# A change to a kernel

A Trainium2 kernel in raw Bass. Each change is traced through the code before it is run; then its result is given, and at the end why.

## The inputs

From the reference program:

~~~python
kernel_name = 'mk_seq_postln_d1_jaxref_r4_6ea101'
~~~

The reference program's inputs, by name, type and shape:

~~~text
L0_attn_u: float32 [1, 4096, 512]
L0_attn_W_in: float32 [512, 2320]
L0_attn_conv_w: float32 [4, 1280]
L0_attn_conv_b: float32 [1280]
L0_attn_dt_bias: float32 [16]
L0_attn_A_log: float32 [16]
L0_attn_D: float32 [16]
L0_attn_norm_scale: float32 [1024]
L0_attn_W_out: float32 [1024, 512]
L0_ffn_W_up: float32 [2048, 512]
L0_ffn_b_up: float32 [2048]
L0_ffn_W_down: float32 [256, 2048]
L0_ffn_b_down: float32 [256]
L0_ffn_W_q: float32 [1024, 256]
L0_ffn_keys: float32 [8, 64, 2, 64]
L0_ffn_down_embed: float32 [4096, 256]
L0_ffn_up_embed: float32 [4096, 512]
~~~

## The kernel

This version passes the check below. Parts that the changes do not touch are left out, as marked.

~~~python
from contextlib import ExitStack
import numpy as np
import concourse.bass as bass
from concourse import mybir
F32 = mybir.dt.float32
U32 = mybir.dt.uint32
ALU = mybir.AluOpType
ACT = mybir.ActivationFunctionType
AX = mybir.AxisListType
P = 128
T = 4096
D = 512
DI = 1024
NS = 128
NH = 16
HD = 64
TAPS = 4
CONV = DI + 2 * NS
DPROJ = 2 * DI + 2 * NS + NH
DC = 2048
DP = 256
EH = 8
TOP = 8
NK = 64
HALF = 64
NE = NK * NK
ROW = DP + D
NT = T // P
KD = D // P
KC = CONV // P
KX = DI // P
KU = DC // P
KP = DP // P
RING = 13
PICKS = EH * TOP
NG = 2 * EH
DTB = 8
EPS = 1e-5
BANK = 512
DIAGS = 3
FIRST_ODD = 3
GROUP = 4
STEPS = PICKS // GROUP
PE_ROWS = [k for k in range(PICKS) if k % GROUP == GROUP - 1 and k < PICKS - GROUP]
DVE_ROWS = [k for k in range(PICKS) if k not in PE_ROWS]
def build(nc, uT, u, W_in, W_out, W_upT, W_downT, W_q, keysT, embed, consts, iota8, conv_w, conv_b,
          dt_bias, A_log, D_cols, norm_cols, b_up, b_down, out):
    with ExitStack() as ctx:
        def sb(name, shape, dt=F32):
            return ctx.enter_context(nc.sbuf_tensor(name, shape, dt))
        def sem(name):
            return ctx.enter_context(nc.semaphore(name))
        w_in = sb("w_in", [P, KD, DPROJ])
        w_out = sb("w_out", [P, KX, D])
        w_up = sb("w_up", [P, KD, DC])
        w_down = sb("w_down", [P, KU, DP])
        w_key = sb("w_key", [P, KP, NG * NK])
        cst = sb("cst", [P, 4, P])
        ident, later, upto, ones = (cst[:, n, :] for n in range(4))
        diag_d = sb("diag_d", [P, KX, P])
        iota = sb("iota", [P, TOP])
# ... lines 62 to 80 left out
        xdt = sb("xdt", [P, DI])
        xdec = sb("xdec", [P, DI])
        state = sb("state", [P, DI])
        x1 = sb("x1", [P, D])
        st6 = sb("st6", [P, 6])
        mv = sb("mv", [P, 2])
        sm = sb("sm", [P, 8])
# ... lines 88 to 97 left out
        acc = sb("acc", [P, 2, D])
        dots = sb("dots", [P, PICKS])
        zp = sb("zp", [P, PICKS])
        coef = sb("coef", [P, PICKS])
        diag_c = sb("diag_c", [P, DIAGS, P])
        st6b = sb("st6b", [P, 6])
        mvb = sb("mvb", [P, 2])
        smb = sb("smb", [P, 2])
        uT_v = ut[:, :].rearrange("p (k c) -> p k c", k=KD)
        btok, cbm = bcb[:, 0, :], bcb[:, 1, :]
        y = xdt
        yT = xdec
        h1T = seg
        u_tok = zs[:, D:DI]
        x1T = zs[:, 0:D].rearrange("p (k c) -> p k c", k=KD)
        hT = zs[:, D + DP:DI].rearrange("p (k c) -> p k c", k=KP)
        allsc = xdt[:, 0:BANK].rearrange("p (n c) -> p n c", n=EH)
        hot = xdt[:, BANK:DI].rearrange("p (k c) -> p k c", k=PICKS)
        raised = ixy[:, 0, :].rearrange("p (n k) -> p n k", k=TOP)
        obuf = acc[:, 1, :]
        bank = [ctx.enter_context(nc.psum_tensor(f"bank{n}", [P, BANK], F32)) for n in range(8)]
        Z_BANKS, SEG_BANKS, XT_BANKS, MISC, YOFF_BANKS = (0, 2), (4, 1, 3, 0), (1, 3), 2, (4, 0)
        Y_BANKS, ST_BANKS, YT_BANKS, OP, XBC_BANKS = (6, 7), (1, 3), (2, 4), 0, (6, 7, 1)
        X1T, UP_BANKS, DOWN, HT, SIM_BANKS, SUM = 3, (2, 4, 0, 6), 7, 1, (6, 7), 5
        stage = ring[:, :, :].rearrange("p a b -> p (a b)")
        WQ_END = NG * DP + NG * NK
        wq_stage = stage[0:HALF, 0:NG * DP].rearrange("p (g c) -> p g c", g=NG)
        key_stage = stage[0:HALF, NG * DP:WQ_END].rearrange("p (g c) -> p g c", g=NG)
        u_stage = [stage[:, a:a + DTB * D].rearrange("p (t k c) -> p t k c", t=DTB, k=KD) for a in (WQ_END, 0)]
        w_small, wdt_in = sem("w_small"), sem("wdt_in")
        w_in_in, w_out_in, w_up_in, w_down_in, wq_in = (
            sem(n) for n in ("w_in_in", "w_out_in", "w_up_in", "w_down_in", "wq_in"))
        ublk_in, ut_in, utok_in = [sem("ublk_in0"), sem("ublk_in1")], sem("ut_in"), sem("utok_in")
        row_in = [sem(f"row_in{n}") for n in range(RING)]
        out_done = sem("out_done")
        zeroed, const_made, expa_made = sem("zeroed"), sem("const_made"), sem("expa_made")
        keyw_mm, keyw_out = sem("keyw_mm"), sem("keyw_out")
        dt_mm, dt_raw, dt_act, dt_dve = sem("dt_mm"), sem("dt_raw"), sem("dt_act"), sem("dt_dve")
        xbc_mm, z_mm, seg_mm, xT_mm, cb_mm, yoff_mm, y_mm, st_mm = (
            sem(n) for n in ("xbc_mm", "z_mm", "seg_mm", "xT_mm", "cb_mm", "yoff_mm", "y_mm", "st_mm"))
        yT_mm, op_mm, x1T_mm, h1_mm, hp_mm, hT_mm, sim_mm, row_pe = (
            sem(n) for n in ("yT_mm", "op_mm", "x1T_mm", "h1_mm", "hp_mm", "hT_mm", "sim_mm", "row_pe"))
        hist_ok, raw_ok, tap_ok, xc_ok, z_ok, am_ok, e_ok, dec_ok = (
            sem(n) for n in ("hist_ok", "raw_ok", "tap_ok", "xc_ok", "z_ok", "am_ok", "e_ok", "dec_ok"))
        yT_ok, sq_ok, rms_ok, ln_ok, x1T_ok, h1_ok, hT_ok, exp_ok, hcur_ok, coef_ok, diag_ok, ln2_ok, kept_ok = (
            sem(n) for n in ("yT_ok", "sq_ok", "rms_ok", "ln_ok", "x1T_ok", "h1_ok", "hT_ok", "exp_ok", "hcur_ok",
                             "coef_ok", "diag_ok", "ln2_ok", "kept_ok"))
        cur_ok, conv_ok, cbm_ok, xdt_ok, g_ok, xdec_ok, yoff_ok, y_half, y_ok, dcy_ok, st_ok, rr_ok, bn_ok, x1_ok, h_ok = (
            sem(n) for n in ("cur_ok", "conv_ok", "cbm_ok", "xdt_ok", "g_ok", "xdec_ok", "yoff_ok", "y_half", "y_ok",
                             "dcy_ok", "st_ok", "rr_ok", "bn_ok", "x1_ok", "h_ok"))
        top1_ok, top2_ok, hot_ok, pick_ok, ixy_ok, idx_ok, soft_ok, dot_ok, zp_ok, row_used, sum_ok, r2_ok, o_ok = (
            sem(n) for n in ("top1_ok", "top2_ok", "hot_ok", "pick_ok", "ixy_ok", "idx_ok", "soft_ok", "dot_ok",
                             "zp_ok", "row_used", "sum_ok", "r2_ok", "o_ok"))
        dve_fence, pool_fence, sp_fence = sem("dve_fence"), sem("pool_fence"), sem("sp_fence")
        block = ctx.enter_context(nc.Block())
        @block.sync
        def _(sp):
            def load_u_block(b):
                sp.dma_start(u_stage[b % 2], uT[b * DTB:(b + 1) * DTB].rearrange("t p (k c) -> p t k c", k=KD))\
                    .then_inc(ublk_in[b % 2], 16)
# ... lines 158 to 166 left out
            sp.wait_ge(y_ok, 2)
            sp.dma_start(u_tok, u[0]).then_inc(utok_in, 16)
            def load_ut(i):
                sp.wait_ge(z_mm, 2 * i)
                sp.sem_inc(sp_fence, 1)
                sp.dma_start(ut[:, :], uT[bass.ds(i, 1)].rearrange("t p c -> p (t c)")).then_inc(ut_in, 16)
            def load_u(i):
                sp.wait_ge(y_ok, 2 * i + 2)
                sp.sem_inc(sp_fence, 1)
                sp.dma_start(u_tok, u[bass.ds(i, 1)].rearrange("t p c -> p (t c)")).then_inc(utok_in, 16)
            def store(t):
                sp.wait_ge(o_ok, t + 1)
                sp.sem_inc(sp_fence, 1)
                sp.dma_start(out[bass.ds(t, 1)].rearrange("t p c -> p (t c)"), obuf).then_inc(out_done, 16)
# ... lines 181 to 194 left out
        def _(pool):
# ... lines 196 to 198 left out
            pool.memset(raw[:, :, 0:TAPS - 1], 0.0).then_inc(zeroed, 1)
            def gathers(t, half, first):
                pool.wait_ge(idx_ok, t + 1)
                pool.sem_inc(pool_fence, 1)
                for k in range(PICKS):
                    j, of = (k - RING, t) if k >= RING else (max(range(k, PICKS, RING)), t - 1)
                    if k >= RING or not first:
                        if j in PE_ROWS:
                            pool.wait_ge(row_pe, len(PE_ROWS) * of + PE_ROWS.index(j) + 1)
                        else:
                            pool.wait_ge(row_used, len(DVE_ROWS) * of + DVE_ROWS.index(j) + 1)
# ... lines 210 to 220 left out
        def _(pe):
# ... lines 222 to 240 left out
            pe.wait_ge(w_in_in, 16)
            def xbc_proj(i, first):
                pe.wait_ge(ut_in, 16 * i + 16)
                if not first:
                    pe.wait_ge(y_ok, 2 * i)
                    pe.wait_ge(st_ok, 2 * i - 1)
                for c in range(KC):
                    for k in range(KD):
                        m = pe.matmul(bank[XBC_BANKS[c // 4]][:, (c % 4) * P:(c % 4 + 1) * P],
                                      w_in[:, k, DI + c * P:DI + (c + 1) * P], uT_v[:, k, :],
                                      start=(k == 0), stop=(k == KD - 1))
                    if c in (3, 7, KC - 1):
                        m.then_inc(xbc_mm, 1)
            def lead(i, first, share):
                for b in range(2):
                    for k in range(KD):
# ... lines 257 to 287 left out
                share(8)
            def products(i, first, share):
                if first:
                    pe.wait_ge(const_made, KX)
# ... lines 292 to 314 left out
                share(11)
            def out_proj(i, first, share):
                pe.wait_ge(y_ok, 2 * i + 2)
                for c in range(KX):
# ... lines 319 to 324 left out
                for c in range(KX):
                    if c % 4 == 0:
                        pe.wait_ge(yT_ok, 2 * i + c // 4 + 1)
                    m = pe.matmul(bank[OP][:, :], yT[:, c * P:(c + 1) * P], w_out[:, c, :],
                                  start=(c == 0), stop=(c == KX - 1))
                    if c == KX // 2:
                        share(12)
                m.then_inc(op_mm, 1)
            def weighted(t, s):
                for k in PE_ROWS:
                    if k // GROUP == s:
                        n = PE_ROWS.index(k)
                        pe.wait_ge(diag_ok, len(PE_ROWS) * t + n + 1)
                        pe.matmul(bank[SUM][:, :], diag_c[:, n % DIAGS, :], ring[:, k % RING, DP:ROW],
                                  start=(n == 0), stop=(n == len(PE_ROWS) - 1)).then_inc(row_pe, 1)
            def tile(i, first, back, ahead):
                def share(s):
                    if back:
                        weighted(i - 1, s)
                if ahead:
                    xbc_proj(i + 1, False)
                share(0)
                pe.wait_ge(x1_ok, i + 1)
                pe.wait_ge(st_ok, 2 * i + 2)
                for k in range(KD):
                    m = pe.transpose(bank[X1T][:, k * P:(k + 1) * P], x1[:, k * P:(k + 1) * P], ident)
                m.then_inc(x1T_mm, 1)
                if first:
                    pe.wait_ge(w_up_in, 16)
                pe.wait_ge(x1T_ok, i + 1)
                for c in range(KU):
                    if c == 12 and ahead:
                        pe.wait_ge(tap_ok, KC * (i + 1) + 4)
                    for k in range(KD):
                        m = pe.matmul(bank[UP_BANKS[c // 4]][:, (c % 4) * P:(c % 4 + 1) * P],
                                      w_up[:, k, c * P:(c + 1) * P], x1T[:, k, :], start=(k == 0), stop=(k == KD - 1))
                    if c % 4 == 3:
                        m.then_inc(h1_mm, 1)
                    if c in (3, 7, 11):
                        share(c // 4 + 1)
                if first:
                    pe.wait_ge(w_down_in, 16)
                if ahead:
                    pe.wait_ge(tap_ok, KC * (i + 1) + 8)
                for c in range(KU):
                    if c % 4 == 0:
                        pe.wait_ge(h1_ok, KU * i + c + 4)
                    m = pe.matmul(bank[DOWN][:, 0:DP], h1T[:, c, :], w_down[:, c, :],
                                  start=(c == 0), stop=(c == KU - 1))
# ... lines 374 to 382 left out
                m.then_inc(hT_mm, 1)
                pe.wait_ge(hT_ok, i + 1)
                for b in range(2):
                    for c in range(KP):
# ... lines 387 to 412 left out
        def _(act):
# ... lines 414 to 438 left out
            def coefs(t, g):
                act.wait_ge(zp_ok, STEPS * t + g + 1)
                act.activation(coef[:, g * GROUP:(g + 1) * GROUP], zp[:, g * GROUP:(g + 1) * GROUP], ACT.Silu)\
                    .then_inc(coef_ok, 1)
                for k in PE_ROWS:
                    if k // GROUP == g:
                        act.wait_ge(coef_ok, STEPS * t + g + 1)
                        n = PE_ROWS.index(k)
                        if n >= DIAGS:
                            act.wait_ge(row_pe, len(PE_ROWS) * t + n - DIAGS + 1)
                        act.activation(diag_c[:, n % DIAGS, :], ident, ACT.Copy, scale=coef[:, k:k + 1])\
                            .then_inc(diag_ok, 1)
            def history(i):
                act.wait_ge(conv_ok, KC * 3 * i)
                act.activation(raw[:, :, 0:TAPS - 1], raw[:, :, P:P + TAPS - 1], ACT.Copy).then_inc(hist_ok, 1)
                act.wait_ge(hist_ok, i)
                act.wait_ge(y_mm, 2 * i)
            def inputs(i, b):
                n = min(4, KC - 4 * b)
                at = bank[XBC_BANKS[b]]
                act.wait_ge(xbc_mm, 3 * i + b + 1)
                act.activation(raw[:, 4 * b:4 * b + n, TAPS - 1:],
                               at[:, 0:n * P].rearrange("p (a c) -> p a c", a=n), ACT.Copy).then_inc(raw_ok, 1)
                for c in range(4 * b, 4 * b + n):
                    act.activation(xc[:, c, :], at[:, (c % 4) * P:(c % 4 + 1) * P], ACT.Identity,
                                   bias=cbias[:, c:c + 1], scale=taps[:, c, TAPS - 1:TAPS]).then_inc(tap_ok, 1)
            def conv_silu(i):
                act.wait_ge(conv_ok, KC * 3 * (i + 1))
                act.activation(xc[:, :, :], xc[:, :, :], ACT.Silu).then_inc(xc_ok, 1)
            def masked_steps(i, which, first):
                act.wait_ge(cur_ok, 2 * i + 2)
                if not first:
                    act.wait_ge(hp_mm, i)
                for hh in which:
                    m = act.activation(seg[:, hh, :], upto, ACT.Copy, scale=cur[:, 1, hh:hh + 1])
                    if hh % 4 == 3:
                        m.then_inc(am_ok, 1)
            def gates(i, first):
                for b in range(2):
                    act.wait_ge(z_mm, 2 * i + b + 1)
                    if b == 0 and not first:
                        act.wait_ge(sim_mm, i)
                    act.activation(zs[:, b * BANK:(b + 1) * BANK], bank[Z_BANKS[b]][:, :], ACT.Silu).then_inc(z_ok, 1)
            def decays(i, first):
                for b, at in enumerate(SEG_BANKS):
                    act.wait_ge(seg_mm, 4 * i + b + 1)
# ... lines 485 to 494 left out
            def turn_y(i):
                for b in range(2):
                    act.wait_ge(yT_mm, 2 * i + b + 1)
                    if b == 0:
                        act.wait_ge(st_mm, 2 * i + 2)
                    act.activation(yT[:, b * BANK:(b + 1) * BANK], bank[YT_BANKS[b]][:, :], ACT.Identity).then_inc(yT_ok, 1)
            def gated_squares(i):
                act.activation(y[:, :], y[:, :], ACT.Square, accum_out=sm[:, 0:1]).then_inc(sq_ok, 1)
            def gated_rms(i):
                act.wait_ge(sq_ok, i + 1)
                act.activation(sm[:, 1:2], sm[:, 0:1], ACT.Sqrt, scale=1.0 / DI, bias=epsc[:, :]).then_inc(rms_ok, 1)
            def deviation(i):
                act.wait_ge(bn_ok, 4 * i + 3)
                act.activation(sm[:, 3:4], mv[:, 1:2], ACT.Sqrt, bias=epsc[:, :]).then_inc(ln_ok, 1)
            def turn_x1(i):
                act.wait_ge(x1T_mm, i + 1)
                act.activation(x1T, bank[X1T][:, :].rearrange("p (a c) -> p a c", a=KD), ACT.Copy).then_inc(x1T_ok, 1)
            def up_silu(i, b):
                act.wait_ge(h1_mm, 4 * i + b + 1)
                for c in range(4 * b, 4 * b + 4):
                    act.activation(h1T[:, c, :], bank[UP_BANKS[b]][:, (c % 4) * P:(c % 4 + 1) * P], ACT.Silu,
                                   bias=bup[:, c:c + 1]).then_inc(h1_ok, 1)
            def turn_h(i):
                act.wait_ge(hT_mm, i + 1)
                act.activation(hT, bank[HT][:, 0:DP].rearrange("p (a c) -> p a c", a=KP), ACT.Copy).then_inc(hT_ok, 1)
            def soft_exp(i):
                act.wait_ge(soft_ok, 4 * i + 1)
                act.activation(raised[:, :, :], raised[:, :, :], ACT.Exp).then_inc(exp_ok, 1)
            def back_sqrt(t):
                act.wait_ge(sum_ok, 4 * t + 4)
                act.activation(smb[:, 0:1], mvb[:, 1:2], ACT.Sqrt, bias=epsc[:, :]).then_inc(ln2_ok, 1)
            def hand_over(i, first):
                act.wait_ge(h_ok, i + 1)
                if not first:
                    act.wait_ge(dot_ok, PICKS * i)
                act.activation(hcur[:, :], h[:, :], ACT.Copy).then_inc(hcur_ok, 1)
            def keep_x1(i, back):
                act.wait_ge(x1_ok, i + 1)
                if back:
                    act.wait_ge(o_ok, i)
                act.activation(acc[:, 0, :], x1[:, :], ACT.Copy).then_inc(kept_ok, 1)
            def tile(i, first, back, ahead):
                def share(s):
                    if back:
                        coefs(i - 1, s)
                share(0)
                if ahead:
                    history(i + 1)
                    inputs(i + 1, 0)
                turn_x1(i)
                share(1)
                if ahead:
                    inputs(i + 1, 1)
                    inputs(i + 1, 2)
                share(2)
                up_silu(i, 0)
                up_silu(i, 1)
                share(3)
                up_silu(i, 2)
                up_silu(i, 3)
                share(4)
                if ahead:
                    conv_silu(i + 1)
                share(5)
                turn_h(i)
                if ahead:
                    masked_steps(i + 1, range(NH // 2), False)
                share(6)
                if ahead:
                    masked_steps(i + 1, range(NH // 2, NH), False)
                share(7)
                if ahead:
                    gates(i + 1, False)
                    decays(i + 1, False)
                soft_exp(i)
                for g in range(8, 12):
                    share(g)
                if ahead:
                    turn_y(i + 1)
                    gated_squares(i + 1)
                for g in range(12, STEPS):
                    share(g)
                hand_over(i, first)
                if ahead:
                    gated_rms(i + 1)
                if back:
                    back_sqrt(i - 1)
                keep_x1(i, back)
                if ahead:
                    deviation(i + 1)
            for b in range(3):
                inputs(0, b)
            masked_steps(0, range(NH), True)
            conv_silu(0)
            gates(0, True)
            decays(0, True)
            turn_y(0)
            gated_squares(0)
            gated_rms(0)
            deviation(0)
            tile(0, True, False, True)
            with act.Fori(1, NT - 1) as i:
                tile(i, False, True, True)
            tile(NT - 1, False, True, False)
            for g in range(STEPS):
                coefs(NT - 1, g)
            back_sqrt(NT - 1)
        @block.vector
        def _(dve):
# ... lines 604 to 607 left out
            for c in range(KX):
                dve.tensor_scalar(diag_d[:, c, :], ident, dcol[:, c:c + 1], None, ALU.mult).then_inc(const_made, 1)
            sp_x = steps[:, :, :].rearrange("p a b -> p (a b)")
            sp_e, sp_p, sp_r = acc[:, 0, :], acc[:, 1, :], x1[:, :]
# ... lines 612 to 620 left out
            dve.wait_ge(dt_dve, 2)
            dve.tensor_tensor(sp_r, sp_e, sp_r, ALU.mult).then_inc(dt_dve, 1)
            dve.wait_ge(dt_dve, 3)
            dve.tensor_tensor(sp_e, sp_r, sp_r, ALU.mult).then_inc(dt_dve, 1)
            dve.wait_ge(dt_dve, 4)
            dve.tensor_scalar(sp_p, sp_e, 1.0 / 17, None, ALU.mult).then_inc(dt_dve, 1)
            for n, odd in enumerate((15, 13, 11, 9, 7, 5, 3)):
                dve.wait_ge(dt_dve, 5 + n)
# ... lines 629 to 631 left out
            dve.scalar_tensor_tensor(out=sp_p, in0=sp_p, scalar=1.0, in1=sp_r, op0=ALU.add, op1=ALU.mult)\
                .then_inc(dt_dve, 1)
            dve.tensor_scalar(sp_x, sp_x, 0.0, 0.5, ALU.max, ALU.mult).then_inc(dt_dve, 1)
            dve.wait_ge(dt_dve, 14)
            dve.tensor_tensor(sp_p, sp_p, sp_x, ALU.add).then_inc(dt_dve, 1)
            dve.wait_ge(dt_dve, 15)
            dve.tensor_scalar(sp_x, sp_p, 2.0, None, ALU.mult).then_inc(dt_dve, 1)
            dve.wait_ge(dt_dve, 16)
            dve.wait_ge(expa_made, 1)
            dve.wait_ge(zeroed, 3)
            def heads(ap):
                return ap.rearrange("p (n c) -> p n c", c=HD)
            def time_steps(i):
                dt_i = steps[:, bass.ds(i, 1), :]
                dve.tensor_scalar(cur[:, 0:1, :], dt_i, 1.0, None, ALU.mult).then_inc(cur_ok, 1)
                dve.scalar_tensor_tensor(out=cur[:, 1:2, :], in0=dt_i, scalar=-1.0, in1=small[:, 2:3, :],
                                         op0=ALU.mult, op1=ALU.mult).then_inc(cur_ok, 1)
            def convolve(i, j):
                for c in range(KC):
                    if j == 0:
                        dve.wait_ge(tap_ok, KC * i + c + 1)
                    else:
                        dve.wait_ge(conv_ok, KC * (3 * i + j - 1) + c + 1)
                    dve.scalar_tensor_tensor(out=xc[:, c, :], in0=raw[:, c, j:j + P], scalar=taps[:, c, j:j + 1],
                                             in1=xc[:, c, :], op0=ALU.mult, op1=ALU.add).then_inc(conv_ok, 1)
            def scan_in(i):
                for b in range(2):
                    dve.wait_ge(xT_mm, 2 * i + b + 1)
                    dve.tensor_tensor(heads(xdt[:, b * BANK:(b + 1) * BANK]), heads(bank[XT_BANKS[b]][:, :]),
                                      cur[:, 0, 8 * b:8 * b + 8].unsqueeze(2).to_broadcast([P, 8, HD]),
                                      ALU.mult).then_inc(xdt_ok, 1)
                dve.wait_ge(dec_ok, 3 * i + 3)
                dve.tensor_tensor(cbm, cbm, upto, ALU.mult).then_inc(cbm_ok, 1)
                dve.wait_ge(xdt_ok, 2 * i + 2)
                dve.wait_ge(e_ok, 4 * i + 4)
                dve.tensor_tensor(heads(xdec[:, :]), heads(xdt[:, :]),
                                  seg[:, :, P - 1:P].to_broadcast([P, NH, HD]), ALU.mult).then_inc(xdec_ok, 1)
                dve.wait_ge(cbm_ok, i + 1)
                dve.wait_ge(xdec_ok, i + 1)
                dve.tensor_tensor(seg[:, :, :], seg[:, :, :], cbm.unsqueeze(1).to_broadcast([P, NH, P]),
                                  ALU.mult).then_inc(g_ok, 1)
            def scan_out(i):
                dve.wait_ge(yoff_mm, 2 * i + 2)
                dve.tensor_tensor(heads(state[:, :]), heads(state[:, :]),
                                  decay[:, 1, :].unsqueeze(2).to_broadcast([P, NH, HD]), ALU.mult).then_inc(dcy_ok, 1)
                for b in range(2):
                    dve.wait_ge(y_mm, 2 * i + 2)
                    dve.tensor_tensor(heads(y[:, b * BANK:(b + 1) * BANK]), heads(bank[YOFF_BANKS[b]][:, :]),
                                      decay[:, 0, 8 * b:8 * b + 8].unsqueeze(2).to_broadcast([P, 8, HD]),
                                      ALU.mult).then_inc(yoff_ok, 1)
                for b in range(2):
                    dve.wait_ge(yoff_ok, 2 * i + b + 1)
                    dve.tensor_tensor(y[:, b * BANK:(b + 1) * BANK], y[:, b * BANK:(b + 1) * BANK], bank[Y_BANKS[b]][:, :],
                                      ALU.add).then_inc(y_half, 1)
                dve.wait_ge(z_ok, 2 * i + 2)
                for b in range(2):
                    dve.wait_ge(y_half, 2 * i + b + 1)
                    dve.tensor_tensor(y[:, b * BANK:(b + 1) * BANK], y[:, b * BANK:(b + 1) * BANK],
                                      zs[:, b * BANK:(b + 1) * BANK], ALU.mult).then_inc(y_ok, 1)
            def new_state(i):
                dve.wait_ge(dcy_ok, i + 1)
                for b in range(2):
                    dve.wait_ge(st_mm, 2 * i + b + 1)
                    dve.tensor_tensor(state[:, b * BANK:(b + 1) * BANK], state[:, b * BANK:(b + 1) * BANK],
                                      bank[ST_BANKS[b]][:, :], ALU.add).then_inc(st_ok, 1)
            def residual(i, first):
                dve.wait_ge(rms_ok, i + 1)
                dve.reciprocal(sm[:, 2:3], sm[:, 1:2]).then_inc(rr_ok, 1)
                dve.wait_ge(rr_ok, i + 1)
                dve.wait_ge(op_mm, i + 1)
                dve.wait_ge(utok_in, 16 * i + 16)
                if not first:
                    dve.wait_ge(kept_ok, i)
                dve.scalar_tensor_tensor(out=x1[:, :], in0=bank[OP][:, :], scalar=sm[:, 2:3], in1=u_tok,
                                         op0=ALU.mult, op1=ALU.add).then_inc(bn_ok, 1)
                dve.wait_ge(bn_ok, 4 * i + 1)
                dve.bn_stats(st6[:, :], x1[:, :]).then_inc(bn_ok, 1)
                dve.wait_ge(bn_ok, 4 * i + 2)
                dve.sem_inc(dve_fence, 1)
                dve.bn_aggr(mv[:, :], st6[:, :]).then_inc(bn_ok, 1)
            def norm1(i):
                dve.wait_ge(ln_ok, i + 1)
                dve.reciprocal(sm[:, 4:5], sm[:, 3:4]).then_inc(bn_ok, 1)
                dve.wait_ge(bn_ok, 4 * i + 4)
                dve.tensor_scalar(x1[:, :], x1[:, :], mv[:, 0:1], sm[:, 4:5], ALU.subtract, ALU.mult).then_inc(x1_ok, 1)
            def private(i):
                dve.wait_ge(hp_mm, i + 1)
                dve.tensor_tensor(h[:, :], bank[DOWN][:, 0:DP], bdown[:, :], ALU.add).then_inc(h_ok, 1)
            def top_halves(i):
                dve.wait_ge(sim_mm, i + 1)
                dve.sem_inc(dve_fence, 1)
                for g in range(NG):
                    m = dve.max(out=v1[:, g, :], in_=bank[SIM_BANKS[g // 8]][:, (g % 8) * NK:(g % 8 + 1) * NK])
                m.then_inc(top1_ok, 1)
                dve.wait_ge(top1_ok, 3 * i + 1)
                dve.sem_inc(dve_fence, 1)
                for g in range(NG):
                    m = dve.max_index(i1[:, g, :], v1[:, g, :], bank[SIM_BANKS[g // 8]][:, (g % 8) * NK:(g % 8 + 1) * NK])
                m.then_inc(top1_ok, 1)
                dve.tensor_tensor(allsc.rearrange("p n (a b) -> p n a b", a=TOP),
                                  v1[:, 0:EH, :].unsqueeze(3).to_broadcast([P, EH, TOP, TOP]),
                                  v1[:, EH:NG, :].unsqueeze(2).to_broadcast([P, EH, TOP, TOP]), ALU.add).then_inc(top1_ok, 1)
            def top_pairs(i):
                dve.wait_ge(top1_ok, 3 * i + 3)
                dve.sem_inc(dve_fence, 1)
                for n in range(EH):
                    m = dve.max(out=v2[:, n, :], in_=allsc[:, n, :])
                m.then_inc(top2_ok, 1)
                dve.wait_ge(top2_ok, 4 * i + 1)
                dve.sem_inc(dve_fence, 1)
                for n in range(EH):
                    m = dve.max_index(pk[:, n, :], v2[:, n, :], allsc[:, n, :])
# ... lines 744 to 757 left out
                for n, one in enumerate((hot_x, hot_y)):
                    dve.wait_ge(hot_ok, 2 * i + n + 1)
                    dve.tensor_tensor(one, one, i1[:, n * EH:(n + 1) * EH, :].unsqueeze(2).to_broadcast([P, EH, TOP, TOP]),
                                      ALU.mult).then_inc(pick_ok, 1)
                for n, one in enumerate((hot_x, hot_y)):
                    dve.wait_ge(pick_ok, 2 * i + n + 1)
                    dve.tensor_reduce(ixy[:, n, :], one.rearrange("p n k a -> p (n k) a"), AX.X, ALU.add).then_inc(ixy_ok, 1)
                dve.wait_ge(ixy_ok, 2 * i + 2)
                dve.scalar_tensor_tensor(out=idx[:, bass.ds(i % 2, 1), :], in0=ixy[:, 0:1, :], scalar=float(NK), in1=ixy[:, 1:2, :],
                                         op0=ALU.mult, op1=ALU.add).then_inc(idx_ok, 1)
            def shifted(i):
                dve.wait_ge(top2_ok, 4 * i + 1)
                dve.wait_ge(idx_ok, i + 1)
                dve.tensor_tensor(raised[:, :, :], v2[:, :, :], v2[:, :, 0:1].to_broadcast([P, EH, TOP]), ALU.subtract)\
                    .then_inc(soft_ok, 1)
            def softmax(i, first):
                dve.wait_ge(exp_ok, i + 1)
                dve.tensor_reduce(psm[:, 0, :], raised[:, :, :], AX.X, ALU.add).then_inc(soft_ok, 1)
                dve.wait_ge(soft_ok, 4 * i + 2)
                dve.reciprocal(psm[:, 1, :], psm[:, 0, :]).then_inc(soft_ok, 1)
                dve.wait_ge(soft_ok, 4 * i + 3)
                if not first:
                    dve.wait_ge(zp_ok, STEPS * i)
                dve.tensor_tensor(prob[:, :, :], raised[:, :, :], psm[:, 1, :].unsqueeze(2).to_broadcast([P, EH, TOP]),
                                  ALU.mult).then_inc(soft_ok, 1)
            def uses(k):
                return len(range(k % RING, PICKS, RING))
            def dots_of(t, g):
                if g == 0:
                    dve.wait_ge(hcur_ok, t + 1)
                for k in range(g * GROUP, (g + 1) * GROUP):
                    dve.wait_ge(row_in[k % RING], 16 * (uses(k) * t + k // RING + 1))
                    dve.scalar_tensor_tensor(out=ring[:, k % RING, 0:DP], in0=ring[:, k % RING, 0:DP], scalar=1.0,
                                             in1=hcur[:, :], op0=ALU.mult, op1=ALU.mult,
                                             accum_out=dots[:, k:k + 1]).then_inc(dot_ok, 1)
                dve.wait_ge(dot_ok, PICKS * t + (g + 1) * GROUP)
                if g == 0:
                    dve.wait_ge(soft_ok, 4 * t + 4)
                at = g * GROUP
                dve.tensor_tensor(zp[:, at:at + GROUP], dots[:, at:at + GROUP],
                                  prob[:, at // TOP, at % TOP:at % TOP + GROUP], ALU.mult).then_inc(zp_ok, 1)
            def weigh(t, g):
                dve.wait_ge(coef_ok, STEPS * t + g + 1)
                for k in DVE_ROWS:
                    if k // GROUP != g:
                        continue
                    n = DVE_ROWS.index(k)
                    half = n % 2 if n >= FIRST_ODD else 0
                    before = n - 1 if n < FIRST_ODD else n - 2
                    if n == 0:
                        dve.wait_ge(kept_ok, t + 1)
                    elif n != FIRST_ODD:
                        dve.wait_ge(row_used, len(DVE_ROWS) * t + before + 1)
                    if n == FIRST_ODD:
                        dve.wait_ge(out_done, 16 * t + 16)
                    if n == FIRST_ODD:
                        dve.tensor_scalar(acc[:, 1, :], ring[:, k % RING, DP:ROW], coef[:, k:k + 1], None, ALU.mult)\
                            .then_inc(row_used, 1)
                    else:
                        dve.scalar_tensor_tensor(out=acc[:, half, :], in0=ring[:, k % RING, DP:ROW],
                                                 scalar=coef[:, k:k + 1], in1=acc[:, half, :],
                                                 op0=ALU.mult, op1=ALU.add).then_inc(row_used, 1)
            def back_stats(t):
                dve.wait_ge(row_used, len(DVE_ROWS) * (t + 1))
                dve.tensor_tensor(acc[:, 0, :], acc[:, 0, :], acc[:, 1, :], ALU.add).then_inc(sum_ok, 1)
                dve.wait_ge(sum_ok, 4 * t + 1)
                dve.wait_ge(row_pe, len(PE_ROWS) * (t + 1))
                dve.tensor_tensor(acc[:, 0, :], acc[:, 0, :], bank[SUM][:, :], ALU.add).then_inc(sum_ok, 1)
                dve.wait_ge(sum_ok, 4 * t + 2)
                dve.bn_stats(st6b[:, :], acc[:, 0, :]).then_inc(sum_ok, 1)
                dve.wait_ge(sum_ok, 4 * t + 3)
                dve.sem_inc(dve_fence, 1)
                dve.bn_aggr(mvb[:, :], st6b[:, :]).then_inc(sum_ok, 1)
            def back_norm(t):
                dve.wait_ge(ln2_ok, t + 1)
                dve.reciprocal(smb[:, 1:2], smb[:, 0:1]).then_inc(r2_ok, 1)
                dve.wait_ge(r2_ok, t + 1)
                dve.tensor_scalar(obuf, acc[:, 0, :], mvb[:, 0:1], smb[:, 1:2], ALU.subtract, ALU.mult)\
                    .then_inc(o_ok, 1)
            def tile(i, first, back, ahead):
                def step(*which):
                    for g in which:
                        if back:
                            dots_of(i - 1, g)
                            if g > 0:
                                weigh(i - 1, g - 1)
                step(0)
                residual(i, first)
                if back:
                    dots_of(i - 1, 1)
                norm1(i)
                if back:
                    weigh(i - 1, 0)
                if ahead:
                    time_steps(i + 1)
                step(2)
                for j in range(TAPS - 1):
                    if ahead:
                        convolve(i + 1, j)
                    step(3 + j)
                private(i)
                step(6, 7)
                top_halves(i)
                top_pairs(i)
                shifted(i)
                step(8)
                if ahead:
                    scan_in(i + 1)
                step(9, 10, 11)
                if ahead:
                    scan_out(i + 1)
                step(12)
                if ahead:
                    new_state(i + 1)
                step(13, 14, 15)
                softmax(i, first)
                if back:
                    weigh(i - 1, STEPS - 1)
                    back_stats(i - 1)
                    back_norm(i - 1)
            time_steps(0)
            for j in range(TAPS - 1):
                convolve(0, j)
            dve.wait_ge(w_out_in, 16)
            for c in range(KX):
                dve.tensor_scalar(w_out[:, c, :], w_out[:, c, :], ncol[:, c:c + 1], None, ALU.mult)\
                    .then_inc(const_made, 1)
            scan_in(0)
            scan_out(0)
            new_state(0)
            tile(0, True, False, True)
            with dve.Fori(1, NT - 1) as i:
                tile(i, False, True, True)
            tile(NT - 1, False, True, False)
            dots_of(NT - 1, 0)
            for g in range(1, STEPS):
                dots_of(NT - 1, g)
                weigh(NT - 1, g - 1)
            weigh(NT - 1, STEPS - 1)
            back_stats(NT - 1)
            back_norm(NT - 1)
def kernel(L0_attn_u, L0_attn_W_in, L0_attn_conv_w, L0_attn_conv_b, L0_attn_dt_bias, L0_attn_A_log, L0_attn_D,
           L0_attn_norm_scale, L0_attn_W_out, L0_ffn_W_up, L0_ffn_b_up, L0_ffn_W_down, L0_ffn_b_down,
           L0_ffn_W_q, L0_ffn_keys, L0_ffn_down_embed, L0_ffn_up_embed):
    import concourse.bacc as bacc
    from concourse.bass_utils import run_bass_kernel_spmd
    def a(x):
        return np.asarray(x)
    def c(x):
        return np.ascontiguousarray(x)
    def rows(x):
        return c(np.broadcast_to(a(x)[None, :], (P, x.shape[0])))
    def cols(x, n):
        return c(a(x).reshape(n, P).T)
# ... lines 912 to 937 left out
    args = [nc.dram_tensor(n, x.shape, mybir.dt.from_np(x.dtype), kind="ExternalInput").ap() for n, x in arrays.items()]
    args.append(nc.dram_tensor("out", (NT, P, D), F32, kind="ExternalOutput").ap())
# ... lines 940 to 943 left out
~~~

## The check

Each version is built for the chip and then run in the instruction-level simulator with its race detector on. The run must end, and the outputs must be finite and agree with the reference within bounds. A version can fail by a data race, a semaphore race, a deadlock, NaN or inf, wrong values, a read of memory that it has not written, or a refusal by the build. The simulator fills memory that was never written with NaN and refuses most reads of bytes that still belong to an earlier tile.

## Change 1, to the kernel above

~~~diff
--- before.py
+++ after.py
@@ -41,7 +41,8 @@
 FIRST_ODD = 3
 GROUP = 4
 STEPS = PICKS // GROUP
-PE_ROWS = [k for k in range(PICKS) if k % GROUP == GROUP - 1 and k < PICKS - GROUP]
+TWO = (7, 8, 9, 11)
+PE_ROWS = [k for k in range(PICKS - GROUP) if k % GROUP == GROUP - 1 or (k % GROUP == GROUP - 2 and k // GROUP in TWO)]
 DVE_ROWS = [k for k in range(PICKS) if k not in PE_ROWS]
 def build(nc, uT, u, W_in, W_out, W_upT, W_downT, W_q, keysT, embed, consts, iota8, conv_w, conv_b,
           dt_bias, A_log, D_cols, norm_cols, b_up, b_down, out):
@@ -114,6 +115,7 @@
         allsc = xdt[:, 0:BANK].rearrange("p (n c) -> p n c", n=EH)
         hot = xdt[:, BANK:DI].rearrange("p (k c) -> p k c", k=PICKS)
         raised = ixy[:, 0, :].rearrange("p (n k) -> p n k", k=TOP)
+        x1_new = xdt[:, 0:D]
         obuf = acc[:, 1, :]
         bank = [ctx.enter_context(nc.psum_tensor(f"bank{n}", [P, BANK], F32)) for n in range(8)]
         Z_BANKS, SEG_BANKS, XT_BANKS, MISC, YOFF_BANKS = (0, 2), (4, 1, 3, 0), (1, 3), 2, (4, 0)
@@ -139,9 +141,9 @@
             sem(n) for n in ("yT_mm", "op_mm", "x1T_mm", "h1_mm", "hp_mm", "hT_mm", "sim_mm", "row_pe"))
         hist_ok, raw_ok, tap_ok, xc_ok, z_ok, am_ok, e_ok, dec_ok = (
             sem(n) for n in ("hist_ok", "raw_ok", "tap_ok", "xc_ok", "z_ok", "am_ok", "e_ok", "dec_ok"))
-        yT_ok, sq_ok, rms_ok, ln_ok, x1T_ok, h1_ok, hT_ok, exp_ok, hcur_ok, coef_ok, diag_ok, ln2_ok, kept_ok = (
+        yT_ok, sq_ok, rms_ok, ln_ok, x1T_ok, h1_ok, hT_ok, exp_ok, hcur_ok, coef_ok, diag_ok, ln2_ok, kept_ok, saved_ok = (
             sem(n) for n in ("yT_ok", "sq_ok", "rms_ok", "ln_ok", "x1T_ok", "h1_ok", "hT_ok", "exp_ok", "hcur_ok",
-                             "coef_ok", "diag_ok", "ln2_ok", "kept_ok"))
+                             "coef_ok", "diag_ok", "ln2_ok", "kept_ok", "saved_ok"))
         cur_ok, conv_ok, cbm_ok, xdt_ok, g_ok, xdec_ok, yoff_ok, y_half, y_ok, dcy_ok, st_ok, rr_ok, bn_ok, x1_ok, h_ok = (
             sem(n) for n in ("cur_ok", "conv_ok", "cbm_ok", "xdt_ok", "g_ok", "xdec_ok", "yoff_ok", "y_half", "y_ok",
                              "dcy_ok", "st_ok", "rr_ok", "bn_ok", "x1_ok", "h_ok"))
@@ -343,12 +345,12 @@
                         weighted(i - 1, s)
                 if ahead:
                     xbc_proj(i + 1, False)
-                share(0)
                 pe.wait_ge(x1_ok, i + 1)
                 pe.wait_ge(st_ok, 2 * i + 2)
                 for k in range(KD):
-                    m = pe.transpose(bank[X1T][:, k * P:(k + 1) * P], x1[:, k * P:(k + 1) * P], ident)
+                    m = pe.transpose(bank[X1T][:, k * P:(k + 1) * P], x1_new[:, k * P:(k + 1) * P], ident)
                 m.then_inc(x1T_mm, 1)
+                share(0)
                 if first:
                     pe.wait_ge(w_up_in, 16)
                 pe.wait_ge(x1T_ok, i + 1)
@@ -529,19 +531,25 @@
                     act.wait_ge(dot_ok, PICKS * i)
                 act.activation(hcur[:, :], h[:, :], ACT.Copy).then_inc(hcur_ok, 1)
             def keep_x1(i, back):
-                act.wait_ge(x1_ok, i + 1)
+                act.wait_ge(saved_ok, i + 1)
                 if back:
                     act.wait_ge(o_ok, i)
                 act.activation(acc[:, 0, :], x1[:, :], ACT.Copy).then_inc(kept_ok, 1)
+            def save_x1(i, first):
+                act.wait_ge(x1_ok, i + 1)
+                if not first:
+                    act.wait_ge(kept_ok, i)
+                act.activation(x1[:, :], x1_new, ACT.Copy).then_inc(saved_ok, 1)
             def tile(i, first, back, ahead):
                 def share(s):
                     if back:
                         coefs(i - 1, s)
+                turn_x1(i)
                 share(0)
+                save_x1(i, first)
                 if ahead:
                     history(i + 1)
                     inputs(i + 1, 0)
-                turn_x1(i)
                 share(1)
                 if ahead:
                     inputs(i + 1, 1)
@@ -572,16 +580,16 @@
                 if ahead:
                     turn_y(i + 1)
                     gated_squares(i + 1)
-                for g in range(12, STEPS):
+                for g in range(12, 15):
                     share(g)
+                if ahead:
+                    gated_rms(i + 1)
+                    deviation(i + 1)
+                share(15)
                 hand_over(i, first)
-                if ahead:
-                    gated_rms(i + 1)
                 if back:
                     back_sqrt(i - 1)
                 keep_x1(i, back)
-                if ahead:
-                    deviation(i + 1)
             for b in range(3):
                 inputs(0, b)
             masked_steps(0, range(NH), True)
@@ -694,18 +702,16 @@
                     dve.wait_ge(st_mm, 2 * i + b + 1)
                     dve.tensor_tensor(state[:, b * BANK:(b + 1) * BANK], state[:, b * BANK:(b + 1) * BANK],
                                       bank[ST_BANKS[b]][:, :], ALU.add).then_inc(st_ok, 1)
-            def residual(i, first):
+            def residual(i):
                 dve.wait_ge(rms_ok, i + 1)
                 dve.reciprocal(sm[:, 2:3], sm[:, 1:2]).then_inc(rr_ok, 1)
                 dve.wait_ge(rr_ok, i + 1)
                 dve.wait_ge(op_mm, i + 1)
                 dve.wait_ge(utok_in, 16 * i + 16)
-                if not first:
-                    dve.wait_ge(kept_ok, i)
-                dve.scalar_tensor_tensor(out=x1[:, :], in0=bank[OP][:, :], scalar=sm[:, 2:3], in1=u_tok,
+                dve.scalar_tensor_tensor(out=x1_new, in0=bank[OP][:, :], scalar=sm[:, 2:3], in1=u_tok,
                                          op0=ALU.mult, op1=ALU.add).then_inc(bn_ok, 1)
                 dve.wait_ge(bn_ok, 4 * i + 1)
-                dve.bn_stats(st6[:, :], x1[:, :]).then_inc(bn_ok, 1)
+                dve.bn_stats(st6[:, :], x1_new).then_inc(bn_ok, 1)
                 dve.wait_ge(bn_ok, 4 * i + 2)
                 dve.sem_inc(dve_fence, 1)
                 dve.bn_aggr(mv[:, :], st6[:, :]).then_inc(bn_ok, 1)
@@ -713,7 +719,7 @@
                 dve.wait_ge(ln_ok, i + 1)
                 dve.reciprocal(sm[:, 4:5], sm[:, 3:4]).then_inc(bn_ok, 1)
                 dve.wait_ge(bn_ok, 4 * i + 4)
-                dve.tensor_scalar(x1[:, :], x1[:, :], mv[:, 0:1], sm[:, 4:5], ALU.subtract, ALU.mult).then_inc(x1_ok, 1)
+                dve.tensor_scalar(x1_new, x1_new, mv[:, 0:1], sm[:, 4:5], ALU.subtract, ALU.mult).then_inc(x1_ok, 1)
             def private(i):
                 dve.wait_ge(hp_mm, i + 1)
                 dve.tensor_tensor(h[:, :], bank[DOWN][:, 0:DP], bdown[:, :], ALU.add).then_inc(h_ok, 1)
@@ -728,6 +734,7 @@
                 for g in range(NG):
                     m = dve.max_index(i1[:, g, :], v1[:, g, :], bank[SIM_BANKS[g // 8]][:, (g % 8) * NK:(g % 8 + 1) * NK])
                 m.then_inc(top1_ok, 1)
+                dve.wait_ge(saved_ok, i + 1)
                 dve.tensor_tensor(allsc.rearrange("p n (a b) -> p n a b", a=TOP),
                                   v1[:, 0:EH, :].unsqueeze(3).to_broadcast([P, EH, TOP, TOP]),
                                   v1[:, EH:NG, :].unsqueeze(2).to_broadcast([P, EH, TOP, TOP]), ALU.add).then_inc(top1_ok, 1)
@@ -790,6 +797,7 @@
                     dve.scalar_tensor_tensor(out=ring[:, k % RING, 0:DP], in0=ring[:, k % RING, 0:DP], scalar=1.0,
                                              in1=hcur[:, :], op0=ALU.mult, op1=ALU.mult,
                                              accum_out=dots[:, k:k + 1]).then_inc(dot_ok, 1)
+            def times_prob(t, g):
                 dve.wait_ge(dot_ok, PICKS * t + (g + 1) * GROUP)
                 if g == 0:
                     dve.wait_ge(soft_ok, 4 * t + 4)
@@ -841,13 +849,8 @@
                             dots_of(i - 1, g)
                             if g > 0:
                                 weigh(i - 1, g - 1)
-                step(0)
-                residual(i, first)
-                if back:
-                    dots_of(i - 1, 1)
-                norm1(i)
-                if back:
-                    weigh(i - 1, 0)
+                            times_prob(i - 1, g)
+                step(0, 1)
                 if ahead:
                     time_steps(i + 1)
                 step(2)
@@ -869,7 +872,12 @@
                 step(12)
                 if ahead:
                     new_state(i + 1)
-                step(13, 14, 15)
+                step(13, 14)
+                if ahead:
+                    residual(i + 1)
+                step(15)
+                if ahead:
+                    norm1(i + 1)
                 softmax(i, first)
                 if back:
                     weigh(i - 1, STEPS - 1)
@@ -885,14 +893,18 @@
             scan_in(0)
             scan_out(0)
             new_state(0)
+            residual(0)
+            norm1(0)
             tile(0, True, False, True)
             with dve.Fori(1, NT - 1) as i:
                 tile(i, False, True, True)
             tile(NT - 1, False, True, False)
             dots_of(NT - 1, 0)
+            times_prob(NT - 1, 0)
             for g in range(1, STEPS):
                 dots_of(NT - 1, g)
                 weigh(NT - 1, g - 1)
+                times_prob(NT - 1, g)
             weigh(NT - 1, STEPS - 1)
             back_stats(NT - 1)
             back_norm(NT - 1)
~~~

### Trace

1. Hunks in order.
   - `PE_ROWS` gains second rows in groups 7, 8, 9 and 11. This changes the `row_pe`, `row_used` and `diag_ok` counts and the `diag_c` slots.
   - `x1_new = xdt[:, 0:D]` is a new name; new semaphore `saved_ok`.
   - PE: the x1 transposes read `x1_new`, and `share(0)` follows them.
   - ACT: `keep_x1` waits `saved_ok`. `save_x1` is new. `turn_x1` goes first. `gated_rms` and `deviation` go before `share(15)`.
   - DVE: `residual` and `norm1` work on `x1_new`, and the `kept_ok` wait is removed. The `allsc` write waits `saved_ok`.
   - DVE: `times_prob` is split out and placed after `weigh(g-1)`. `residual(i+1)` runs after step 14 and `norm1(i+1)` after step 15. The prologue and tail match.

2. Row lists. PE_ROWS = 3,7,11,15,19,23,27,30,31,34,35,38,39,43,46,47,51,55,59, so 19 rows; DVE_ROWS has 45. All wait formulas use `len` and `index`. DVE_ROWS begins 0,1,2,4, so FIRST_ODD (n=3) is k=4 in group 1, as before. n=4 waits for n=2 through `before`. Each accumulator half stays chained.

3. Do the three diag slots block? `coefs` waits for row n-3.
   - Group 7: n=7,8 need rows 4,5 (groups 4,5).
   - Group 8: n=9,10 need rows 6,7 (groups 6,7).
   - Group 9: n=11,12 need rows 8,9 (groups 7,8).
   - Group 10: n=13 needs row 10 (group 8).
   - Group 11: n=14,15 need rows 11,12 (group 9).
   - Groups 12, 13, 14: n=16,17,18 need rows 13,14,15 (groups 10,11,11).

   A group never needs its own or a later group's matmul. The tightest cases are groups 8 and 9, which need part of the group just before. `share(8)` ends `lead` and `share(11)` ends `products`. The positions of PE shares 5, 6, 7, 9 and 10 are left out. Group 7 must see share 5 before ACT reaches `gates`. Nothing printed puts share 5 behind `gates`.

4. Slot reuse across tiles: n=0,1,2 carry no `row_pe` wait. ACT passed `back_sqrt(t-1)`, which waits `sum_ok`, which DVE raises after `row_pe >= 19*t`. The old diagonals have been read, and bank 5 has been read before the next `start`.

5. Ring reuse: row k follows k-13. Row 47 follows 34 (PE, group 8), 51 follows 38 (group 9), 59 follows 46 and 60 follows 47 (group 11). The gathers choose `row_pe` or `row_used` by membership. Row 59 is dotted in step 14, after `scan_out`, and group 11's coefficients come from step 11's zp. No cycle there.

6. What else lives in `xdt[:, 0:512]` when `residual(i+1)` writes it? `y` and `allsc` do.
   - PE's y transposes end before ACT `turn_y` and before `op_mm`, which `residual` waits.
   - ACT `gated_squares` rewrites y in place. `gated_rms` waits `sq_ok`, and `residual` waits `rms_ok`.
   - Product matmuls reading `xdt` precede `y_mm`, which `scan_out` waits.
   - `allsc` was last read by DVE before `scan_in(i+1)`.

   All earlier accesses are ordered.

7. Who may overwrite `x1_new` too soon? The next writer is `allsc` in `top_halves(i+1)`. ACT's read is covered by `dve.wait_ge(saved_ok, i + 1)`. PE's transposes precede `x1T_mm`, `x1T_ok`, the MLP and `sim_mm`, which `top_halves` waits. `hot` is the other half. `scan_in` comes later on DVE. The removed `share(0)` position carried no protection for this read.

8. `x1` itself: `save_x1(i)` waits `x1_ok` i+1 and `kept_ok` i; `keep_x1(i)` waits `saved_ok` i+1 and `o_ok` i. So the removed `kept_ok` wait in `residual` has its replacement at the new writer. In the prologue DVE used `x1` as `sp_r` before `x1_ok`. `weigh(t,0)` still waits `kept_ok` t+1 before touching `acc`.

9. Small tiles. `sm[:,1:2]` for i+1 is written after ACT saw `x1_ok` for i, past its reader. `bn_ok` gets three increments in `residual` and one in `norm1`, so 4 per tile; `deviation(i+1)` waits 4(i+1)+3. The same-engine reads after writes keep their semaphores, which the Trainium skill's VectorE page says are required despite the DRAIN.

10. Banks. `residual` reads bank 0 after `op_mm`. PE next runs shares on bank 5 and `xbc_proj` on 6,7,1, guarded by `y_ok` and `st_ok`. Bank 0's next writer is the up projection at c=8, behind `x1_ok`. Bank 3 is taken by the transposes after `st_ok` 2i+2. No two engines meet in a bank; the Trainium skill's PSUM page makes the bank (by quadrant) the unit to guard.

11. Cycle test, tile 1.
    - DVE finishes step 14, so zp_ok is 15. Weigh 13 needs coefs 13, which ACT reaches after `turn_y` and `gated_squares`.
    - ACT coefs(14) needs zp_ok 15 and row 15, both available. Then `gated_rms(2)` lets `residual(2)` run.
    - PE's `op_mm` needs share 12, whose coefficient comes from step 12. Good.
    - `residual` raises bn_ok to 4·2+3=11, and `deviation(2)` proceeds.
    - DVE step 15 needs coefs(14), already past. `norm1(2)` has ln_ok 3.
    - ACT `share(15)` needs step 15. `softmax`, weigh 15, `back_stats`, `back_sqrt`, `back_norm` and `keep_x1` follow.

12. Tile start. PE needs `x1_ok` i+1, raised in tile i-1 (or the prologue for 0), and raises `x1T_mm` before `share(0)`. ACT's `turn_x1` therefore comes before `coefs(0)` without a cycle. `save_x1` sits before `share(1)`, far ahead of `top_halves`. Last tile: `residual(31)` runs in loop trip 30; tile 31 with `ahead` False adds none. Tail: `times_prob(31, 0..15)` is complete.

13. `u_tok`: does the load arrive? `residual(i+1)` needs utok_in 16(i+2), and `load_u(i+1)` waits y_ok 2i+4, raised before step 12. The new order requires SP to issue it before `store(i-1)`, whose `o_ok` now follows `residual(i+1)`. The SP loop is left out. Event order in the old code was already y_ok then o_ok, so the printed lines show no fault. The region: `hT(i)` was read before `gates(i+1)` (`sim_mm`), and `turn_h(i+1)` comes after `x1_ok`.

14. `times_prob` after `weigh(g-1)`: it waits dot_ok for its group, and soft_ok 4t+4 at g=0. `weigh(g-1)` needs only zp of g-1. `softmax` overwrites `prob` after zp_ok 16i, satisfied by step 15. `hcur` is still guarded by dot_ok 64i.

15. Weighing: no printed fault. The riskiest new access is the `x1_new` alias over `y`/`allsc`, closed by `op_mm` plus `rms_ok` on entry and by `dve.wait_ge(saved_ok, i + 1)` on exit. The residual risk is a deadlock through the unseen SP order or PE share positions. The forecast is that the version passes.

Verdict before the run: it passes the check (chance of passing: 80 in 100).

### Result

The version passed the check.

## Why change 1 passed

A near version deadlocked:

~~~text
DeadlockException: Deadlock detected!
simulate(): machine quiescent with 10 timeline(s) still parked — deadlock:
  Core 0: ACT waits for PE, PE waits for ACT.
  The program has branches, so an instruction said to be still to come may never run.
  Core 0: ACT is stuck at I-2959 (Activation, kernel.py:513): x1T_mm (Sem144) is 1 and must be >= 2. PE I-2290 (Matmult, kernel.py:352) would add 1, but comes 5 instructions after I-2280, where PE is stuck; 1 more instruction would add to it.
[cut]
~~~

From that version to this one:

~~~diff
--- before.py
+++ after.py
@@ -346,5 +346,4 @@
                 if ahead:
                     xbc_proj(i + 1, False)
-                share(0)
                 pe.wait_ge(x1_ok, i + 1)
                 pe.wait_ge(st_ok, 2 * i + 2)
@@ -352,4 +351,5 @@
                     m = pe.transpose(bank[X1T][:, k * P:(k + 1) * P], x1_new[:, k * P:(k + 1) * P], ident)
                 m.then_inc(x1T_mm, 1)
+                share(0)
                 if first:
                     pe.wait_ge(w_up_in, 16)
~~~

In tile i, ACT now opens with `turn_x1(i)`, which waits for `x1T_mm` to reach i + 1, and only afterwards runs `share(0)`, that is `coefs(i - 1, 0)`. Row 3 is in PE_ROWS with n = 0, so PE's `share(0)` waits on `diag_ok` for a diagonal that this very `coefs` call makes. PE must therefore issue its x1 transposes, with `m.then_inc(x1T_mm, 1)`, before its own `share(0)`. This version does that, and ACT and PE take the two steps in the same order.

The near version kept PE's `share(0)` ahead of the transposes. Its message shows ACT at the `x1T_mm` wait with value 1 and 2 needed, which is tile 1. PE is stuck at I-2280, ahead of I-2290, the transpose that would add 1. The printed part of the message does not name PE's semaphore, but it says that PE waits for ACT. Of PE's waits in tile 1 up to the transposes, `ut_in` is raised by a DMA and `y_ok`, `st_ok` and `x1_ok` by DVE, so the one left to ACT is `diag_ok` in `weighted(0, 0)`. Tile 0 got through because `back` is False there and `share` does nothing.

The transposes themselves wait on `x1_ok` and `st_ok`. The printed DVE code raises both in the preceding tile or the prologue, so they need nothing from ACT's later work in this tile.

The rule comes from the code and the message: each in-order queue must reach its increment before a wait that depends on the other queue's answer. The pass is a simulator result; a chip run is not run.

The trace in hindsight. Step 12 decided the case: PE "raises `x1T_mm` before `share(0)`", so ACT's `turn_x1` before `coefs(0)` makes no cycle. It named the exact order that the near version breaks, but did not spell out that row 3's `diag_ok` wait would close the loop, and step 15 ranked the buffer alias above it. The recounts hold: 19 PE rows, 45 DVE rows, `bn_ok` 11 for `deviation(2)`, and 31 as the last tile.

Steps 3, 5, 6 and 13 leaned on left-out lines: the positions of PE's middle shares, the gathers, the product matmuls and the SP loop. The pass settles the open deadlock doubts about the share positions and SP order for the simulated run, and the simulator found no race there.

To carry over. When a wait is moved to the front of one engine's tile, check that the other engine issues the matching increment before any wait that needs what the first engine does next. Test a middle tile, since the first may skip the deferred work.
